# A change to a kernel

A Trainium2 kernel in raw Bass. Each change is traced through the code before it is run; then its result is given, and at the end why.

## The inputs

From the reference program:

~~~python
kernel_name = 'mk_gnn_preln_d4_gnn_r32_11d26d'
~~~

The reference program's inputs, by name, type and shape:

~~~text
x: float32 [3125, 128]
src: int32 [103125]
dst: int32 [103125]
edge_attr_32: float32 [103125, 32]
edge_weight: float32 [103125]
L0_gnn_W1: float32 [128, 288]
L0_gnn_b1: float32 [128]
L0_gnn_W2: float32 [128, 128]
L0_gnn_b2: float32 [128]
L0_gnn_Wu: float32 [128, 128]
L0_gnn_bu: float32 [128]
L0_gnn_gamma: float32 [128]
L0_gnn_beta: float32 [128]
L1_gnn_W1l: float32 [256, 128]
L1_gnn_W1r: float32 [256, 128]
L1_gnn_b1: float32 [256]
L1_gnn_W2l: float32 [48, 256]
L1_gnn_W2r: float32 [48, 256]
L1_gnn_b2: float32 [48]
L1_gnn_W3l: float32 [128, 48]
L1_gnn_W3r: float32 [128, 48]
L1_gnn_b3: float32 [128]
L2_gnn_Wl: float32 [3, 128, 128]
L2_gnn_bl: float32 [3, 128]
L2_gnn_Wr: float32 [3, 128, 128]
L3_gnn_W1: float32 [128, 128]
L3_gnn_b1: float32 [128]
L3_gnn_W2: float32 [128, 128]
L3_gnn_b2: float32 [128]
~~~

## The kernel

This version passes the check below. Parts that the changes do not touch are left out, as marked.

~~~python
import math
from contextlib import ExitStack
import concourse.bass as bass
from concourse import mybir
F32 = mybir.dt.float32
F16 = mybir.dt.float16
BF16 = mybir.dt.bfloat16
F8 = mybir.dt.float8e4
I32 = mybir.dt.int32
ALU = mybir.AluOpType
ACT = mybir.ActivationFunctionType
AX = mybir.AxisListType
P = 128
# ... lines 14 to 17 left out
NT = (N + P - 1) // P
# ... lines 19 to 31 left out
CP = EPAD // P
# ... lines 33 to 42 left out
UP = 2048.0
# ... lines 44 to 54 left out
A_KEY, A_LO, A_W1, A_W2 = range(4)
# ... lines 56 to 64 left out
GT = 4
G = (NT + GT - 1) // GT
# ... lines 67 to 78 left out
def tiles_of(c):
    return range(FIRST_TILE[c], FIRST_TILE[c + 1])
# ... lines 81 to 91 left out
def group_ap(dram, c):
    t0, t1 = tiles_of(c)[0], tiles_of(c)[-1] + 1
    return dram[t0 * P:t1 * P, :].rearrange("(t p) f -> p t f", p=P)
# ... lines 95 to 112 left out
KEPT = 256
def share_buffers(nc, d):
    top = Carver(d["arena"])
    top.at = H_FIRST - SHARED // 2
    for name, shape, dt in (
# ... lines 118 to 122 left out
            ("per_dst", [P, PAIR, 2, PCOLS], F32)):
# ... lines 124 to 146 left out
    before = [k for k in range(g % SLOTS_P, g + 1, SLOTS_P) if not SLOTS_P <= k < SLOTS_P + AHEAD_P]
# ... lines 148 to 160 left out
def prepare(nc, new, d):
    sb = d["carve"]
# ... lines 163 to 172 left out
    lo_i = early("lo_i", [P, CP], I32)
    low_i = early("low_i", [P, CP], I32)
    adj_rec = early("adj_rec", [P, CP, 4], F16)
# ... lines 176 to 178 left out
    before = early("before", [P, PARTS_OF_ROW, PWINS], F16)
# ... lines 180 to 198 left out
    b1 = one_strip(d, at + 3, 2 * KEPT + 2048, [P, D], F32)
# ... lines 200 to 206 left out
    sb.at = NT * ROW_T
# ... lines 208 to 210 left out
    sb.at = -(-(NT * ROW_T + (3 + 2) * QE) // 32) * 32
    hl = sb("pq_parts", [P, 3, GT, 2, 2, D], F16)
# ... lines 213 to 221 left out
    base_f = sb("band_base", [BR, BT], F32)
    x = d["x_all"]
    w_ab = sb("w_ab", [D, 2 * D], F32)
    w_c = sb("w_c", [ED, D], F32)
    w_sq = sb("w_sq", [D, 3 * D], F32)
    stats = sb("stats", [P, NT, 6], F32)
# ... lines 228 to 233 stand in the diff
    assert sb.at <= H_FIRST - SHARED // 2
    def in_spans(row):
        return row.rearrange("p (q e) -> p q e", e=SPAN)
    dst_in, edges_in, w_in, blocks_in = new("dst_in"), new("edges_in"), new("wab_in"), new("blocks_in")
    x_in = [new(f"x_in{c}") for c in range(G)]
# ... lines 239 to 248 left out
    per_dst_ready, zeroed, w_squared, w_sums, w_rooted = (new("per_dst_ready"), new("zeroed"), new("w_squared"),
                                                          new("w_sums"), new("w_rooted"))
    varied, stded, normed, h_ready = new("varied"), new("stded"), new("normed"), new("h_ready")
    ht_psum, ht_sb, pq_psum = new("ht_psum"), new("ht_sb"), new("pq_psum")
    p_out, q_out, parts_hi, parts_lo = new("p_out"), new("q_out"), new("parts_hi"), new("parts_lo")
    h_stored, pq_stored, phl_stored = new("h_stored"), *([new(f"{name}_stored{k}") for k in range(3)]
# ... lines 255 to 269 stand in the diff
        return psum[:, 2 + 2 * (c % 2):4 + 2 * (c % 2), :].rearrange("p b f -> p (b f)")[
            :, 0:len(tiles_of(c)) * 2 * D].rearrange("p (t a f) -> p t a f", a=2, f=D)
    def sync(sp):
        for dst, src in ((dst_i, d["dst"][0:EPAD]), (nxt_i, d["dst"][1:EPAD + 1])):
            sp.dma_start(dst, src.rearrange("(p q e) -> p q e", p=P, e=SPAN)).then_inc(dst_in, 16)
        sp.dma_start(src_i[:, :], d["src"][0:EPAD].rearrange("(p c) -> p c", p=P)).then_inc(edges_in, 16)
        sp.dma_start(w_sb, d["w"][0:EPAD].rearrange("(p q e) -> p q e", p=P, e=SPAN)).then_inc(edges_in, 16)
        for c in range(G):
            t = slice(tiles_of(c)[0], tiles_of(c)[-1] + 1)
            sp.dma_start(x[:, t], group_ap(d["x"], c)).then_inc(x_in[c], 16)
            if c == 1:
                sp.dma_start(w_ab[:, 0:D], d["L0_W1"][0:D, :]).then_inc(w_in, 16)
                sp.dma_start(w_ab[:, D:2 * D], d["L0_W1"][D:2 * D, :]).then_inc(w_in, 16)
                sp.dma_start(w_c[:, :], d["L0_W1"][2 * D:2 * D + ED, :]).then_inc(w_in, 16)
                sp.dma_start(b1[:, :], d["L0_b1"].rearrange("(a f) -> a f", a=1).broadcast_to([P, D])
                             ).then_inc(w_in, 16)
        for k in range(2):
            sp.dma_start(w_c2[k * ED:(k + 1) * ED, :], d["L0_W1"][2 * D:2 * D + ED, :]).then_inc(w_c_in, 16)
# ... lines 288 to 293 stand in the diff
        sp.dma_start(d["adj_rec"][EPAD:EPAD + P, :], zeros[:, 0:2].bitcast(F16)).then_inc(adj_stored, 16)
        sp.dma_start(d["QHL"][0:EDGE, :], zeros[0:EDGE, 0:P].bitcast(F16)).then_inc(stored, 16)
        for c in range(G):
            t = slice(tiles_of(c)[0], tiles_of(c)[-1] + 1)
            n, k = len(tiles_of(c)), c % 3
            if c == 3:
                sp.wait_ge(start_cols, 1)
                for q in range(2):
                    sp.dma_start(ea[:, q], d["ea_quads"][q]).then_inc(ea_in[q], 16)
            if c == 5:
# ... lines 304 to 311 stand in the diff
            sp.dma_start(group_ap(d["Q"], c), pq[:, k, 0:n, 1]).then_inc(pq_stored[k], 16)
            sp.dma_start(group_ap(d["h0"], c), x[:, t]).then_inc(h_stored, 16)
        sp.wait_ge(adj_stored, 32)
        sp.wait_ge(h_stored, 16 * G)
        for k in range(3):
            sp.wait_ge(pq_stored[k], 48 * len(range(k, G, 3)))
        sp.wait_ge(stored, 16 * 2)
    def gpsimd(pool):
# ... lines 320 to 338 left out
        nc.gpsimd.iota(band_no[:, :], [[0, 1]], base=-2 * ED, channel_multiplier=1,
                       allow_small_or_imprecise_dtypes=True).then_inc(agg_cleared, 1)
        nc.gpsimd.iota(iota_band[:, :], [[1, BAND]], base=0, channel_multiplier=0,
                       allow_small_or_imprecise_dtypes=True).then_inc(agg_cleared, 1)
        nc.gpsimd.iota(iota_lo[:, :], [[1, P]], base=0, channel_multiplier=0,
                       allow_small_or_imprecise_dtypes=True).then_inc(agg_cleared, 1)
        nc.gpsimd.iota(iota_key[:, :], [[1, PKEY]], base=0, channel_multiplier=0,
                       allow_small_or_imprecise_dtypes=True).then_inc(agg_cleared, 1)
        nc.gpsimd.memset(minus_most[:, :], -COUNT_MOST).then_inc(agg_cleared, 1)
        nc.gpsimd.memset(d["agg_all"][:, :], 0.0).then_inc(agg_cleared, 1)
# ... lines 349 to 355 left out
        for col in range(PCOLS):
            nc.gpsimd.indirect_dma_start(
                rows[:, col].rearrange("p e k -> p (e k)"), None, d["adj_rec"],
# ... lines 359 to 361 left out
        nc.gpsimd.tensor_copy(node_side[0:2 * ED, :, :], w_parts[:, :].rearrange(
            "p (a f) -> p a f", a=1).broadcast_to([2 * ED, BANDS_HELD, 2 * D])).then_inc(sides, 1)
        for k in range(3):
            pool.wait_ge(phl_stored[k], 16 * len(range(k, G, 3)))
        pool.wait_ge(src_of_ready, 2)
    def vector(dve):
# ... lines 368 to 376 left out
            for q in range(PARTS_OF_ROW):
                last = nc.vector.tensor_scalar(before[:, q, :], first[:, :], begins[:, q:q + 1], None, ALU.is_gt)
            last.then_inc(begun, 1)
        def edge_fields():
            dve.wait_ge(edges_in, 32)
            nc.vector.tensor_scalar(in_spans(low_i[:, :]), dst_i, WRAP - 1, None, ALU.bitwise_and)
# ... lines 383 to 393 stand in the diff
                                                in1=in_spans(adj_rec[:, :, A_W1]), op0=ALU.mult,
                                                op1=ALU.subtract))
            dve.sem_inc(adj_recs, 1)
        def starts():
            dve.wait_ge(rows_in, 16 * PCOLS)
            for col in range(PCOLS):
# ... lines 400 to 406 left out
            dve.sem_inc(start_cols, 1)
            nc.vector.tensor_copy(start_i[:, :], start_col[:, 0:PCOLS]).then_inc(pair_starts, 1)
        def bands():
# ... lines 410 to 418 left out
            for i in range(BT):
                last = nc.vector.tensor_scalar(rel_b[:, i], dst_b[:, i], base_f[:, i:i + 1], None, ALU.subtract)
            step(last)
            dve.sem_inc(rel_ready, 1)
        def add_bias(c):
            n, k = len(tiles_of(c)), c % 3
            dve.wait_ge(pq_psum, c + 1)
            if c >= 3:
                dve.wait_ge(pq_stored[k], 48 * (c // 3))
                dve.wait_ge(phl_stored[k], 16 * (c // 3))
            rows_of_b = b1[:, :].rearrange("p (a f) -> p a f", a=1).broadcast_to([P, n, D])
            nc.vector.tensor_tensor(pq[:, k, 0:n, 1], product_of(c)[:, :, 1], rows_of_b, ALU.add
                                    ).then_inc(q_out, 1)
        def low_parts(c):
            n, k = len(tiles_of(c)), c % 3
            dve.wait_ge(parts_hi, c + 1)
            for a in range(2):
                last = nc.vector.scalar_tensor_tensor(
                    out=hl[:, k, 0:n, a, 1], in0=pq[:, k, 0:n, a], scalar=S_MSG, in1=hl[:, k, 0:n, a, 0],
                    op0=ALU.mult, op1=ALU.subtract)
            last.then_inc(parts_lo, 1)
        def row_lengths():
            dve.wait_ge(ends_psum, 1)
            step(nc.vector.tensor_tensor(length, psum[:, 7, 0:PCOLS], start_col[:, 0:PCOLS], ALU.subtract))
            dve.sem_inc(start_cols, 1)
# ... lines 444 to 446 left out
        def row_fields():
# ... lines 448 to 453 left out
            step(nc.vector.tensor_scalar(past, past, OUTSIDE, base[:, 0:1], ALU.mult, ALU.subtract))
            dve.wait_ge(pair_rows, 16 * PCOLS)
            step(nc.vector.tensor_tensor(rows[:, :, :, A_KEY], rows[:, :, :, A_KEY], past, ALU.add))
            dve.sem_inc(rows_keyed, 1)
        def spread(c):
# ... lines 459 to 462 left out
            for t in tiles_of(c):
                last = nc.vector.bn_aggr(mv[:, t, :], stats[:, t, :])
            last.then_inc(varied, 1)
        def low_weights():
            dve.wait_ge(w_hi, 1)
            nc.vector.scalar_tensor_tensor(out=w_parts[:, D:2 * D], in0=w_c2[:, :], scalar=S_W,
                                           in1=w_parts[:, 0:D], op0=ALU.mult, op1=ALU.subtract
                                           ).then_inc(w_split, 1)
        def ea_low(q):
            dve.wait_ge(hi_done, q + 1)
            nc.vector.scalar_tensor_tensor(out=ea_lo[:, q], in0=ea[:, q], scalar=S_EA, in1=ea_hi[:, q],
                                           op0=ALU.mult, op1=ALU.subtract).then_inc(lo_done, 1)
# ... lines 475 to 522 left out
    def scalar(act):
        def copy_p(c):
            n, k = len(tiles_of(c)), c % 3
            act.wait_ge(q_out, c + 1)
            if c >= 3:
                act.wait_ge(pq_stored[k], 48 * (c // 3))
                act.wait_ge(phl_stored[k], 16 * (c // 3))
            nc.scalar.copy(pq[:, k, 0:n, 0], product_of(c)[:, :, 0]).then_inc(p_out, 1)
        def high_parts(c):
# ... lines 532 to 546 stand in the diff
            if c >= 2:
                act.wait_ge(pq_psum, c - 1)
            nc.scalar.copy(hT[:, c % 2, 0:n * P], psum[:, c % 2, 0:n * P]).then_inc(ht_sb, 1)
        def ea_high(q):
            act.wait_ge(ea_in[q], 16)
            nc.scalar.activation(ea_hi[:, q], ea[:, q], ACT.Copy, scale=S_EA).then_inc(hi_done, 1)
            if q:
                act.wait_ge(squared, q)
            nc.scalar.activation(ea_trash[:, :], ea[:, q], ACT.Square, accum_out=ea_sq[:, q:q + 1]
# ... lines 556 to 561 stand in the diff
        copy_ht(0)
        for c in range(G):
            if c + 3 < G:
                rooted(c + 3)
            if c + 2 < G:
                relued(c + 2)
            if c + 1 < G:
# ... lines 569 to 577 stand in the diff
        ea_high(1)
        act.wait_ge(w_sums, 1)
        nc.scalar.activation(norms[:, 0:3 * D], psum[:, 6, 0:3 * D], ACT.Sqrt).then_inc(w_rooted, 1)
        half = BLOCKS // 2
        act.wait_ge(block_psum, 2)
        for i in range(2):
            at = slice(i * half, (i + 1) * half)
            nc.scalar.copy(d["rel_of"][:, at, :], psum[:, 2 + i, 0:half].rearrange(
                "p (a e) -> p a e", e=1).broadcast_to([P, half, 2])).then_inc(rel_of_ready, 1)
        for col in range(0, PCOLS, 2):
            act.wait_ge(field_psum, col + 1)
            m = min(P, J * PAIRS - col * P)
            nc.scalar.copy(d["fields"][:, :, col * P:col * P + m, :], twice(psum[:, 4 + col % 4, :], m)
                           ).then_inc(field_act, 1)
    def tensor(pe):
# ... lines 593 to 599 left out
        def transposes(c):
            pe.wait_ge(h_ready, c + 1)
# ... lines 602 to 650 left out
                else:
                    pe.wait_ge(field_act, (col - 4) // 2 + 1)
            for k in range(4):
                last = nc.tensor.matmul(psum[:, 4 + col % 4, k * P:(k + 1) * P], rows[:, col, :, k],
                                        ident_h[:, :], start=True, stop=True)
            last.then_inc(field_psum, 1)
    d.update(
        rows=rows, past=past, w_slot=w_slot, w_half=w_half, bad=bad, bad_rows=bad_rows, dst_i=dst_i, nxt_i=nxt_i,
        w_sb=w_sb, rel_b=rel_b, out_of=out_of, length=length, sums=sums, out_sum=out_sum, most=most, norms=norms,
        b1_rows=b1, per_dst=per_dst, per_dst_ready=per_dst_ready, agg_cleared=agg_cleared, sides=sides,
        w_rooted=w_rooted, field_act=field_act, field_dve=field_dve, rel_of_ready=rel_of_ready, h_stored=h_stored, w_in=w_in)
    return sync, gpsimd, vector, scalar, tensor
def edge_pass(nc, new, d, prepared):
    NS, NPRE, NAB = 3, 2, BANDS_HELD
    prepare_sync, prepare_gpsimd, prepare_vector, prepare_scalar, prepare_tensor = prepared
    with ExitStack() as ctx:
        carve = d["carve"]
        carve.at = -(-NT * NCOL // 2 // 32) * 32
        sb = carve
# ... lines 670 to 689 left out
        last = sb("flag_parts", [P, 8], F32)
# ... lines 691 to 707 left out
        hot_t, hot_ds = new("hot_t"), new("hot_ds")
# ... lines 709 to 767 left out
        with nc.Block() as block:
# ... lines 769 to 862 left out
            def _(pool):
                prepare_gpsimd(pool)
                def gather(g):
# ... lines 866 to 871 left out
                    for k in range(blocks_of(g)):
                        b = g * MB + k
                        nc.gpsimd.indirect_dma_start(
                            slot_of(d, g)[:, k, :], None, d["PHL"],
# ... lines 876 to 879 left out
            def _(dve):
# ... lines 881 to 895 left out
                def pair_hots(r):
# ... lines 897 to 904 left out
                    nc.vector.tensor_tensor(in_twos(hot_lo[:, u]), every_row(row_lo, PAIRS), field(A_LO, P),
# ... lines 906 to 916 left out
                def low_parts(g):
# ... lines 918 to 921 left out
                    nc.vector.scalar_tensor_tensor(out=msg_lo[:, g % 2, 0:n], in0=pre_of(g), scalar=0.0,
                                                   in1=msg_hi[:, g % 2, 0:n], op0=ALU.max,
                                                   op1=ALU.subtract).then_inc(cut, 1)
# ... lines 925 to 933 left out
                def ea_low(q):
# ... lines 935 to 938 left out
                    nc.vector.scalar_tensor_tensor(out=ea_lo[:, k], in0=ea[:, k], scalar=S_EA, in1=ea_hi[:, k],
                                                   op0=ALU.mult, op1=ALU.subtract).then_inc(lo_done, 1)
# ... lines 941 to 953 left out
                def degrees():
# ... lines 955 to 959 left out
                    dve.sem_inc(degrees_read, 1)
# ... lines 961 to 968 left out
                def update(t):
# ... lines 970 to 975 left out
                    dve.sem_inc(u_read, 1)
# ... lines 977 to 981 left out
                def residual(t):
# ... lines 983 to 985 left out
                    step(nc.vector.tensor_scalar(y[:, :], y[:, :], y_mv[:, 0:1], y_std[:, 0:1], ALU.subtract, ALU.mult))
# ... lines 987 to 989 left out
                    dve.sem_inc(x_ready, 1)
                    step(nc.vector.bn_stats(x_stats[:, :], x[:, k]))
                    nc.vector.bn_aggr(x_mv[:, :], x_stats[:, :]).then_inc(x_varied, 1)
                def normalise(t):
                    dve.wait_ge(x_rooted, t + 1)
                    step(nc.vector.reciprocal(x_std[:, :], x_std[:, :]))
                    nc.vector.tensor_scalar(v[:, :], x[:, t % 2], x_mv[:, 0:1], x_std[:, 0:1], ALU.subtract, ALU.mult
                                            ).then_inc(v_given, 1)
                def low_of_tile(t):
                    dve.wait_ge(hi_parts, t + 1)
                    nc.vector.tensor_tensor(parts.of(1, t), v[:, :], parts.of(0, t), ALU.subtract
                                            ).then_inc(lo_parts_made, 1)
                def count_bad():
# ... lines 1003 to 1007 left out
                    dve.sem_inc(flagged, 1)
                def most_of_attributes():
# ... lines 1010 to 1012 left out
                    dve.sem_inc(flagged, 1)
# ... lines 1014 to 1028 left out
                per_dst, bad, bad_rows = d["per_dst"], d["bad"], d["bad_rows"]
# ... lines 1030 to 1045 left out
                def degrees_of_rows():
                    linked(nc.vector.reduce_sum(sums[:, 2], w_half, axis=AX.X))
                    nc.vector.tensor_scalar(per_dst[:, 0, 0], sums[:, 1], 1 / UP, None, ALU.mult)
                    nc.vector.tensor_copy(per_dst[:, 0, 1], sums[:, 0])
                    nc.vector.tensor_tensor(per_dst[:, 1, 1], d["length"], sums[:, 0], ALU.subtract)
                    linked(nc.vector.tensor_tensor(sums[:, 3], sums[:, 2], sums[:, 1], ALU.subtract))
                    nc.vector.tensor_scalar(per_dst[:, 1, 0], sums[:, 3], 1 / UP, None, ALU.mult
                                            ).then_inc(d["per_dst_ready"], 1)
# ... lines 1054 to 1062 left out
                def most_of_weights():
                    dve.wait_ge(d["w_rooted"], 1)
                    dve.wait_ge(d["w_in"], 64)
                    b1 = d["b1_rows"]
                    for a in range(3):
                        nc.vector.reduce_max(most[:, a:a + 1], norms[:, a * D:(a + 1) * D], axis=AX.X)
                    linked(nc.vector.scalar_tensor_tensor(out=norms[:, 3 * D:4 * D], in0=b1, scalar=-1.0, in1=b1,
# ... lines 1070 to 1086 left out
                def left_over(s):
# ... lines 1088 to 1106 left out
                        bad_order()
                    if s in (15, 16):
                        bad_weights(s - 15)
                    if 17 <= s < 17 + PARTS_OF_ROW:
                        sum_bad(s - 17)
                    if s == 17 + PARTS_OF_ROW:
                        sum_all_bad()
                dve.wait_ge(d["agg_cleared"], 6)
                dve.wait_ge(d["rel_of_ready"], 2)
                dve.wait_ge(d["field_act"], len(range(0, PCOLS, 2)))
                dve.wait_ge(d["field_dve"], len(range(1, PCOLS, 2)))
                nc.vector.memset(last[:, :], 0.0).then_inc(cleared, 1)
                hold_rows()
                hots(0)
                pair_hots(0)
                for s in range(MG + LAST):
                    if s == FOLD + 1:
                        dve.wait_ge(fold_read, 2)
# ... lines 1125 to 1160 left out
            def _(act):
                prepare_scalar(act)
                def ea_high(q):
# ... lines 1164 to 1167 left out
                    nc.scalar.activation(ea_hi[:, k], ea[:, k], ACT.Copy, scale=S_EA).then_inc(hi_done, 1)
# ... lines 1169 to 1175 left out
                def relu(g):
# ... lines 1177 to 1180 left out
                    nc.scalar.activation(msg_hi[:, g % 2, 0:n], pre_of(g), ACT.Relu).then_inc(relued, 1)
                def matrix_out(r):
                    if r >= 3:
                        act.wait_ge(aw_stored[r % 3], 16 * (r // 3))
                    for j in range(UNITS):
# ... lines 1186 to 1192 left out
                        nc.scalar.activation(over_of[:, 0:n * PKEY].rearrange("p (t a) -> p t a", t=NT),
                                             third_of(r, j, 0), ACT.Relu, bias=minus_most[:, 0:1],
                                             accum_out=over[:, unit:unit + 1]).then_inc(counted, 1)
                        nc.scalar.activation(columns_of_unit(
                            aw_out[:, r % 3, :].rearrange("p (t n) -> p t n", t=NT), j), third_of(r, j, 1), ACT.Copy,
                            scale=1 / UP).then_inc(halves_out, 1)
                def keep_folded():
                    act.wait_ge(folded, 1)
                    nc.scalar.copy(w2u[:, :], psum[:, 7, 0:D]).then_inc(fold_read, 1)
                    nc.scalar.copy(b2u[:, :], psum[:, 7, D:2 * D]).then_inc(fold_read, 1)
# ... lines 1203 to 1205 left out
                def root_y(t):
                    act.wait_ge(y_varied, t + 1)
                    nc.scalar.activation(y_std[:, :], y_mv[:, 1:2], ACT.Sqrt, bias=d["eps"][:, 0:1]).then_inc(y_rooted, 1)
                def root_x(t):
                    act.wait_ge(x_varied, t + 1)
                    nc.scalar.activation(x_std[:, :], x_mv[:, 1:2], ACT.Sqrt, bias=d["eps"][:, 0:1]).then_inc(x_rooted, 1)
                def high_of_tile(t):
                    act.wait_ge(v_given, t + 1)
                    nc.scalar.activation(v[:, :], v[:, :], ACT.Relu, scale=parts.up).then_inc(v_relued, 1)
                    act.wait_ge(v_relued, t + 1)
                    nc.scalar.copy(parts.of(0, t), v[:, :]).then_inc(hi_parts, 1)
# ... lines 1217 to 1240 left out
            def _(pe):
# ... lines 1242 to 1288 left out
                def turn_degrees():
                    pe.wait_ge(d["per_dst_ready"], 1)
                    for a in range(PAIR):
                        done = nc.tensor.transpose(psum[0:2 * PCOLS, 7, a * P:(a + 1) * P],
                                                   d["per_dst"][:, a].rearrange("p q c -> p (q c)"), d["ident"][:, :])
# ... lines 1294 to 1312 left out
                pe.wait_ge(d["sides"], 1)
# ... lines 1314 to 1335 left out
def crowded_records(nc, new, d):
# ... lines 1337 to 1345 left out
    loaded, made, built, stored = new("r_loaded"), new("r_made"), new("r_built"), new("r_stored")
    def sync(sp):
# ... lines 1348 to 1350 left out
        sp.dma_start(d["records"].rearrange("(p c) k -> p c k", p=P), rec[:, :, :]).then_inc(stored, 16)
        sp.dma_start(d["dst_row"].rearrange("(p c) -> p c", p=P), dst_f[:, :]).then_inc(stored, 16)
        sp.wait_ge(stored, 32)
    def vector(dve):
# ... lines 1355 to 1366 left out
        dve.sem_inc(built, 1)
    return sync, vector
def crowded_edge_pass(nc, new, d):
    R = -(-E // BLK)
    STEPS = 10
    def sb(name, shape, dt):
        return d["carve"]("any_" + name, shape, dt)
# ... lines 1374 to 1400 left out
    block_done, cleared, stored, out_free = sem("block_done"), sem("cleared"), sem("stored"), sem("out_free")
    dve_step, pace = sem("dve_step"), sem("pace")
    def await_count(eng, sem, count):
        eng.wait_ge(sem, count)
        eng.sem_inc(pace, 1)
    def sync(sp):
        sp.dma_start(rhs[0:ED, :], d["L0_W1"][2 * D:2 * D + ED, :]).then_inc(w_in, 16)
        sp.wait_ge(w_in, 16)
        sp.sem_inc(out_free, 1)
        with sp.Fori(0, J) as j:
# ... lines 1411 to 1421 left out
            sp.dma_start(d["counts"][bass.ds(j, 1)].rearrange("a p k -> p (a k)"),
                         matrix[:, 0]).then_inc(stored, 16)
            sp.dma_start(d["aw"][bass.ds(j, 1)].rearrange("a p k -> p (a k)"),
                         matrix[:, 1]).then_inc(stored, 16)
            sp.dma_start(d["agg"][:, bass.ds(j * W, W)], agg_win[:, :]).then_inc(stored, 16)
            sp.dma_start(d["deg"][:, bass.ds(j * W, W)], deg_win[:, :]).then_inc(stored, 16)
            await_count(sp, stored, (j + 1) * 64)
            sp.sem_inc(out_free, 1)
    def gpsimd(pool):
# ... lines 1431 to 1450 left out
        pool.sem_inc(block_done, 1)
    def vector(dve):
        def block_of(j, n):
# ... lines 1454 to 1463 left out
            link(nc.vector.tensor_tensor(rest, w, wts[:, :, 0], ALU.subtract))
            link(nc.vector.tensor_copy(wts[:, :, 1], rest))
            nc.vector.tensor_copy(w3[:, 1], wts[:, :, 1])
            link(nc.vector.tensor_tensor(rest, rest, wts[:, :, 1], ALU.subtract))
# ... lines 1468 to 1476 left out
            link(nc.vector.tensor_scalar(key[:, :], row[:, :, 0:2], key0[:, bass.ds(j, 1)], None,
                                         ALU.subtract))
# ... lines 1479 to 1485 left out
            dve.sem_inc(hots, 1)
# ... lines 1487 to 1491 left out
            dve.sem_inc(relued, 1)
# ... lines 1493 to 1541 left out
class Norm:
    def __init__(self, nc, new, sb, name):
        self.nc = nc
        self.stats = sb(name + "_stats", [P, GT, 6], F32)
        self.mv = sb(name + "_mv", [P, GT, 2], F32)
        self.std = sb(name + "_std", [P, GT], F32)
        self.varied, self.rooted = new(name + "_varied"), new(name + "_rooted")
    def on_vector(self, dve, link, out, x, c):
# ... lines 1550 to 1553 left out
        for i in range(n):
            last = nc.vector.bn_aggr(self.mv[:, i, :], self.stats[:, i, :])
# ... lines 1556 to 1558 left out
        for i in range(n):
            last = nc.vector.tensor_scalar(out[:, i, :], x[:, i, :], self.mv[:, i, 0:1], self.std[:, i:i + 1],
                                           ALU.subtract, ALU.mult)
        return last
    def on_scalar(self, act, eps, c):
        n = len(tiles_of(c))
        act.wait_ge(self.varied, c + 1)
        self.nc.scalar.activation(self.std[:, 0:n], self.mv[:, 0:n, 1], ACT.Sqrt,
                                  bias=eps[:, 0:1]).then_inc(self.rooted, 1)
# ... lines 1568 to 1585 left out
class Split:
    def __init__(self, nc, new, name, v, parts, squares=None, trash=None):
# ... lines 1588 to 1591 left out
    def on_scalar(self, act, c):
# ... lines 1593 to 1595 left out
        self.nc.scalar.activation(v, v, ACT.Relu, scale=self.parts.up).then_inc(self.relued, 1)
        act.wait_ge(self.relued, c + 1)
        self.nc.scalar.copy(self.parts.of(0, tiles), v).then_inc(self.hi, 1)
        if self.squares is not None:
            for i, t in enumerate(tiles_of(c)):
                if t:
                    act.wait_ge(self.squared, t)
                self.nc.scalar.activation(self.trash[:, :], v[:, i, :], ACT.Square, scale=self.parts.down,
                                          accum_out=self.squares[:, t:t + 1]).then_inc(self.squared, 1)
    def on_vector(self, dve, c):
# ... lines 1606 to 1610 left out
        self.nc.vector.tensor_tensor(self.parts.of(1, tiles), v, self.parts.of(0, tiles),
                                     ALU.subtract).then_inc(self.done, 1)
        dve.wait_ge(self.done, c + 1)
def crowded_tail(nc, new, d):
    SLOTS = 3
    d["carve"].at = 0
    def sb(name, shape, dt):
        return d["carve"]("any_" + name, shape, dt)
# ... lines 1619 to 1638 left out
    y_ready, x_ready, normed = new("t_y"), new("t_x"), new("t_normed")
# ... lines 1640 to 1665 left out
    def sync(sp):
        def store_x(c):
            sp.wait_ge(x_ready, c + 1)
            sp.dma_start(group_ap(d["x1"], c), x[:, c % SLOTS, 0:len(tiles_of(c))]).then_inc(
                x_stored[c % SLOTS], 16)
        sp.wait_ge(cleared, 1)
        last = NT - 1
# ... lines 1673 to 1684 left out
        for c in range(G + 1):
            if c < G:
                m, slot = len(tiles_of(c)), c % SLOTS
                if c >= SLOTS:
                    sp.wait_ge(normed, c - SLOTS + 1)
                    sp.wait_ge(x_stored[slot], 16 * (c // SLOTS))
                sp.dma_start(h0[:, slot, 0:m], group_ap(d["h0"], c)).then_inc(node_in[slot], 16)
                sp.dma_start(x[:, slot, 0:m], group_ap(d["x"], c)).then_inc(node_in[slot], 16)
# ... lines 1693 to 1713 left out
    def scalar(act):
# ... lines 1715 to 1717 left out
        nc.scalar.copy(w2u[:, :], psum[:, 1, 0:D]).then_inc(fold_sb, 1)
        nc.scalar.copy(biases[0:1, :], psum[0:1, 2, 0:D]).then_inc(fold_sb, 1)
# ... lines 1720 to 1725 left out
    def vector(dve):
# ... lines 1727 to 1742 left out
        def sum_and_norm(c):
# ... lines 1744 to 1750 left out
            dve.sem_inc(y_ready, 1)
            norm_y.on_vector(dve, link, y, y, c).then_inc(y_normed, 1)
        sum_and_norm(0)
        for c in range(G):
# ... lines 1755 to 1759 left out
            dve.sem_inc(normed, 1)
            dve.sem_inc(split.given, 1)
            split.on_vector(dve, c)
    return gpsimd, sync, tensor, scalar, vector
def crowded_layer(nc, new, d):
# ... lines 1765 to 1768 left out
    add_rows, load_nodes, update, root, normalise = crowded_tail(nc, new, d)
# ... lines 1770 to 1773 left out
    def sync(sp):
        d["crowded"]["SP"] = sp.value_load(flag, min_val=0, max_val=1)
        with sp.If(d["crowded"]["SP"] >= 1):
            write_records(sp)
            sp.sem_inc(records_kept, 1)
            load_blocks(sp)
            sp.sem_inc(sums_kept, 1)
# ... lines 1781 to 1814 left out
class Layer:
    def __init__(self, nc, new, d, name, ctx, parts):
        self.nc, self.d, self.name, self.ctx, self.parts = nc, d, name, ctx, parts
        self.new = lambda n: new(name + "_" + n)
# ... lines 1819 to 1825 left out
    def sb(self, name, shape, dt):
        return self.ctx.enter_context(self.nc.sbuf_tensor(self.name + "_" + name, shape, dt))
# ... lines 1828 to 1844 left out
    def load_counts(self, pool):
        every = slice(0, NT)
        copy = h_copy(self.d)
        with pool.If(self.d["crowded"]["Pool"] >= 1):
            self.nc.gpsimd.memset(copy, 0.0).then_inc(self.h_copied, 1)
            pool.wait_ge(self.h_copied, 1)
            self.nc.gpsimd.tensor_tensor(copy[:, :, 0:self.parts.width], self.parts.of(0, every),
# ... lines 1852 to 1875 left out
    def copy_sums(self, act, c):
# ... lines 1877 to 1880 left out
        self.nc.scalar.activation(self.aggT[0:rows, c % 2, 0:n], self.psum[0:rows, 0, 0:n], ACT.Copy,
                                  scale=self.parts.down_of(rows)).then_inc(self.agg_sb, 1)
    def transpose_h(self, pe, c):
        transpose_parts(self.nc, self.d, self.parts, pe, c, self.ht_psum, self.ht_sb)
    def copy_ht(self, act, c):
# ... lines 1886 to 1889 left out
        self.nc.scalar.activation(self.hT[0:rows, c % 2, 0:n], self.psum[0:rows, 1, 0:n], ACT.Copy,
                                  scale=self.parts.down_of(rows)).then_inc(self.ht_sb, 1)
# ... lines 1892 to 1900 left out
def wide_layer(nc, new, d, crowded):
    with ExitStack() as ctx:
# ... lines 1903 to 1921 left out
        with nc.Block() as block:
# ... lines 1923 to 1999 left out
            def _(act):
                crowded_scalar(act)
                def high(c):
                    n, tiles = len(tiles_of(c)), slice(tiles_of(c)[0], tiles_of(c)[-1] + 1)
                    act.wait_ge(given, c + 1)
                    nc.scalar.copy(out.of(0, tiles), v[:, 0:n, :]).then_inc(hi, 1)
                def relu(c):
# ... lines 2007 to 2010 left out
                    for k in range(2):
                        last = nc.scalar.activation(h1T[:, c % 2, k, 0:n], psum[:, 2 + 2 * (c % 2) + k, 0:n], ACT.Relu,
                                                    bias=b1_col[:, k:k + 1])
# ... lines 2014 to 2030 left out
            def _(dve):
# ... lines 2032 to 2044 left out
                def cut(c):
# ... lines 2046 to 2052 left out
                    nc.vector.tensor_tensor(out.of(1, tiles), v[:, 0:n, :], out.of(0, tiles),
                                            ALU.subtract).then_inc(done, 1)
# ... lines 2055 to 2069 left out
                def reach_of_second():
# ... lines 2071 to 2073 left out
                    dve.sem_inc(bounds_read, 1)
                    link(nc.vector.tensor_tensor(bounds[:, 1], bounds[:, 1], b2_abs[:, :], ALU.add))
                    for k, scale in enumerate((d["scale_y"], d["scale_h2"])):
                        link(nc.vector.reduce_max(scale[:, 1:2], bounds[:, k], axis=AX.X))
                        link(nc.vector.tensor_scalar(scale[:, 1:2], scale[:, 1:2], 1e-30, 1 / F16_ROOM, ALU.max, ALU.mult))
                        link(nc.vector.reciprocal(scale[:, 0:1], scale[:, 1:2]))
# ... lines 2080 to 2088 left out
def late_layers(nc, new, d):
# ... lines 2090 to 2092 left out
    with ExitStack() as ctx:
        def sb(name, shape, dt):
            return ctx.enter_context(nc.sbuf_tensor("late_" + name, shape, dt))
# ... lines 2096 to 2109 left out
        w, bias = sb("w", [P, 2, 2, D], F32), sb("bias", [P, 2, D], F32)
# ... lines 2111 to 2139 left out
        x_in, x_ready, x_stored, normed = sem("x_in"), sem("x_ready"), sem("x_stored"), sem("normed")
# ... lines 2141 to 2154 left out
        with nc.Block() as block:
            @block.sync
            def _(sp):
                def load_weights(k):
                    s, number = k % 2, k - 2
                    if k == OUT:
# ... lines 2161 to 2164 left out
                        sp.dma_start(bias[:, s], d["L1_b3"].rearrange("(a f) -> a f", a=1).broadcast_to([P, D])
# ... lines 2166 to 2171 left out
                    sp.dma_start(bias[:, s], d["L2_bl"][number:number + 1, :].broadcast_to([P, D])).then_inc(w_in[s], 16)
# ... lines 2173 to 2176 left out
                def load_x(source, c, i):
                    if i >= 1:
                        sp.wait_ge(x_stored, 16 * i)
                        sp.wait_ge(normed, i)
                    sp.dma_start(x[:, 0:len(tiles_of(c))], group_ap(source, c)).then_inc(x_in, 16)
                def store_x(target, c, i):
                    sp.wait_ge(x_ready, i + 1)
                    sp.dma_start(group_ap(target, c), x[:, 0:len(tiles_of(c))]).then_inc(x_stored, 16)
# ... lines 2185 to 2208 left out
            def _(pool):
                copy = h_copy(d)
                every = slice(0, NT)
                with pool.If(d["crowded"]["Pool"] >= 1):
                    for k in range(LL):
# ... lines 2214 to 2216 left out
                        nc.gpsimd.memset(copy, 0.0).then_inc(h_copied, 1)
                        pool.wait_ge(h_copied, 2 * k + 1)
                        nc.gpsimd.tensor_tensor(copy[:, :, 0:takes[k].width], takes[k].of(0, every),
# ... lines 2220 to 2232 left out
                pool.wait_ge(normed, 2 * G)
                for i, c in enumerate(order[G:]):
# ... lines 2235 to 2237 left out
                    pool.dma_start(x[:, 0:m], group_ap(d["x3"], c)).then_inc(x3_in, 16)
                    pool.wait_ge(x3_ready, i + 1)
                    if c < G - 1:
                        pool.dma_start(group_ap(d["out"], c), x[:, 0:m]).then_inc(out_stored, 16)
# ... lines 2242 to 2434 left out
            def _(act):
                def sums_out(n):
# ... lines 2437 to 2441 left out
                    if k > NARROW:
                        act.wait_ge(ht_psum, n - G + 1)
                        nc.scalar.activation(hT[0:rows, n % 2, 0:nodes], psum[0:rows, 1, 0:nodes], ACT.Copy,
                                             scale=parts.down_of(rows)).then_inc(ht_sb, 1)
                    act.wait_ge(summed, n + 1)
                    nc.scalar.activation(aggT[0:rows, n % 2, 0:width], psum[0:rows, SUM_BANK[n % 2], 0:width], ACT.Copy,
                                         scale=parts.down_of(rows)).then_inc(agg_sb, 1)
# ... lines 2449 to 2482 left out
                def copy_t(m):
# ... lines 2484 to 2487 left out
                    nc.scalar.activation(wide_hT[m % 2][:, 0:nodes], psum[:, (1, 7)[m % 2] if m < G else 1, 0:nodes],
                                         ACT.Copy, scale=gives[LAST].down if m < G else 1.0).then_inc(ht3_sb, 1)
                def copy_sums(n):
# ... lines 2491 to 2495 left out
                    nc.scalar.copy(aggT[:, n % 2, 0:m], psum[:, 0, 0:m]).then_inc(agg3_sb, 1)
# ... lines 2497 to 2516 left out
                for c in range(G + 2):
# ... lines 2518 to 2521 left out
                    if 1 <= c <= G:
                        n = len(tiles_of(c - 1))
                        act.wait_ge(combined3, c)
                        nc.scalar.activation(out[:, 0:n], out[:, 0:n], ACT.Relu).then_inc(relued3, 1)
# ... lines 2526 to 2528 left out
            def _(dve):
                link = linker(dve, dve_sem)
                dinv = d["dinv"]
                def head(k):
# ... lines 2533 to 2538 left out
                    rows, scale = bias[:, k % 2], scales[k]
# ... lines 2540 to 2545 left out
                    link(nc.vector.reduce_max(scale[:, 1:2], bound[:, 0], axis=AX.X))
                    link(nc.vector.tensor_scalar(scale[:, 1:2], scale[:, 1:2], 1e-30, 1 / F16_ROOM, ALU.max, ALU.mult))
                    nc.vector.reciprocal(scale[:, 0:1], scale[:, 1:2]).then_inc(scaled, 1)
                def narrow(n):
# ... lines 2550 to 2556 left out
                    dve.sem_inc(combined, 1)
                    dve.sem_inc(split[NARROW].given, 1)
                    split[NARROW].on_vector(dve, c)
                def give_normed(k, c, m):
                    link(norm[k].on_vector(dve, link, v[:, 0:m], x[:, 0:m], c))
                    dve.sem_inc(normed, 1)
                def widen(n):
                    c = n % G
                    m = len(tiles_of(c))
                    rows = bias[:, OUT % 2].rearrange("p (a f) -> p a f", a=1).broadcast_to([P, m, D])
# ... lines 2567 to 2577 left out
                    dve.sem_inc(combined, 1)
                    dve.sem_inc(x_ready, 1)
                    give_normed(OUT, c, m)
                    dve.sem_inc(split[OUT].given, 1)
                    split[OUT].on_vector(dve, c)
                def combine_normed(n):
                    k, c = n // G, n % G
                    m, t0 = len(tiles_of(c)), tiles_of(c)[0]
                    dve.wait_ge(rooted, n - 2 * G + 1)
                    link(nc.vector.tensor_tensor(s_agg[:, 0:m], s_agg[:, 0:m], d["eps_deg"][:, t0:t0 + m], ALU.max))
                    link(nc.vector.reciprocal(s_agg[:, 0:m], s_agg[:, 0:m]))
                    dve.wait_ge(u_psum, n + 1)
                    for i, t in enumerate(tiles_of(c)):
                        last = nc.vector.scalar_tensor_tensor(
                            out=v[:, i, :], in0=psum[:, 3, i * D:(i + 1) * D], scalar=s_h[:, t:t + 1],
                            in1=bias[:, k % 2], op0=ALU.mult, op1=ALU.add)
# ... lines 2594 to 2599 left out
                    dve.sem_inc(combined, 1)
                    if k == LAST:
                        dve.wait_ge(x_in, 16 * (G + c + 1))
                        link(nc.vector.tensor_tensor(x[:, 0:m], x[:, 0:m], v[:, 0:m], ALU.add))
                        dve.sem_inc(x_ready, 1)
                        give_normed(LAST, c, m)
                    dve.sem_inc(split[k].given, 1)
                    split[k].on_vector(dve, c)
                def scale(m):
# ... lines 2609 to 2614 left out
                def combine(n):
                    c, k = order[n], n // G
                    m, t0 = len(tiles_of(c)), tiles_of(c)[0]
# ... lines 2618 to 2620 left out
                    link(nc.vector.tensor_tensor(out[:, 0:m], psum[:, 2, 0:m * D].rearrange("p (t f) -> p t f", f=D),
                                                 g[k][:, t0:t0 + m], ALU.add))
# ... lines 2623 to 2627 left out
                    dve.sem_inc(combined3, 1)
# ... lines 2629 to 2639 left out
                for m in range(3):
                    scale(m)
                combine_normed(LL * G - 1)
                for m in range(3, G):
                    scale(m)
                for c in range(G + 1):
                    if c < G:
                        combine(c)
                    if c >= 1:
                        scale(G + c - 1)
                for c in range(G):
# ... lines 2651 to 2654 left out
                    dve.sem_inc(x3_ready, 1)
# ... lines 2656 to 2658 left out
        def new(name):
            held.append(nc.alloc_semaphore(name=name))
            return held[-1]
# ... lines 2662 to 2741 left out
def kernel(**inputs):
# ... lines 2743 to 2771 left out
    for name, shape in (("records", (EPAD, REC)), ("adj_rec", (EPAD + P, 4)), ("rel", (EPAD,)),
                        ("PHL", (NPAD, 2 * D)), ("QHL", (EDGE + NPAD, 2 * D)), ("dst_row", (EPAD,)), ("h0", (NPAD, D)), ("P", (NPAD, D)),
# ... lines 2774 to 2777 left out
        d[name] = nc.dram_tensor("dram_" + name, shape, F16 if name in ("adj_rec", "rel", "PHL", "QHL") else F32, kind="Internal").ap()
# ... lines 2779 to 2782 left out
~~~

## The check

Each version is built for the chip and then run in the instruction-level simulator with its race detector on. The run must end, and the outputs must be finite and agree with the reference within bounds. A version can fail by a data race, a semaphore race, a deadlock, NaN or inf, wrong values, a read of memory that it has not written, or a refusal by the build. The simulator fills memory that was never written with NaN and refuses most reads of bytes that still belong to an earlier tile.

## Change 1, to the kernel above

~~~diff
--- before.py
+++ after.py
@@ -228,6 +228,7 @@
     mv = sb("mv", [P, NT, 2], F32)
     std = sb("std", [P, NT], F32)
     rstd = sb("rstd", [P, NT], F32)
+    shift = sb("shift", [P, NT], F32)
     ones_h = sb("ones_h", [P, 1], F16)
     ea_trash = sb("ea_trash", [P, GE], F16)
     per_dst = d["s_per_dst"]
@@ -255,15 +256,13 @@
                                                          for name in ("pq", "phl"))
     agg_cleared, w_c_in, w_hi, w_split, src_of_ready, sides = (new("agg_cleared"), new("w_c_in"), new("w_hi"),
                                                                new("w_split"), new("src_of_ready"), new("sides"))
-    stored, rel_of_ready = new("prep_stored"), new("rel_of_ready")
+    stored, rel_of_ready, lo_bits, lo_cast = new("prep_stored"), new("rel_of_ready"), new("lo_bits"), new("lo_cast")
     def normalise(dve, step, c):
         t0, t1 = tiles_of(c)[0], tiles_of(c)[-1] + 1
         dve.wait_ge(stded, c + 1)
         step(nc.vector.reciprocal(rstd[:, t0:t1], std[:, t0:t1]))
-        for t in tiles_of(c):
-            last = nc.vector.tensor_scalar(x[:, t, :], x[:, t, :], mv[:, t, 0:1], rstd[:, t:t + 1],
-                                           ALU.subtract, ALU.mult)
-        last.then_inc(normed, 1)
+        nc.vector.scalar_tensor_tensor(out=shift[:, t0:t1], in0=mv[:, t0:t1, 0], scalar=-1.0, in1=rstd[:, t0:t1],
+                                       op0=ALU.mult, op1=ALU.mult).then_inc(normed, 1)
     def twice(bank, m):
         return bank.rearrange("p (k e o) -> p k e o", k=4, o=1)[:, :, 0:m, :].broadcast_to([P, 4, m, 2])
     def product_of(c):
@@ -288,6 +287,7 @@
         for out, src in ((dst_b, d["dst"][0:EPAD]), (src_b, d["src"])):
             sp.dma_start(out[:, :, :], src.rearrange("(i p e) -> p i e", p=BR, e=P)).then_inc(blocks_in, 16)
         sp.wait_ge(adj_recs, 1)
+        sp.wait_ge(lo_cast, 1)
         sp.dma_start(d["adj_rec"][0:EPAD, :].rearrange("(p c) k -> p c k", p=P), adj_rec[:, :, :]
                      ).then_inc(adj_stored, 16)
         sp.wait_ge(zeroed, 1)
@@ -304,8 +304,6 @@
                 sp.wait_ge(rel_ready, 1)
                 sp.dma_start(d["rel"].rearrange("(i p e) -> p i e", p=BR, e=P), rel_b[:, :, :]).then_inc(stored, 16)
             sp.wait_ge(parts_lo, c + 1)
-            sp.dma_start(group_ap(d["PHL"], c), hl[:, k, 0:n, 0].rearrange("p t q f -> p t (q f)")
-                         ).then_inc(phl_stored[k], 16)
             sp.dma_start(group_ap(d["QHL"][EDGE:EDGE + NPAD, :], c),
                          hl[:, k, 0:n, 1].rearrange("p t q f -> p t (q f)")).then_inc(pq_stored[k], 16)
             sp.dma_start(group_ap(d["P"], c), pq[:, k, 0:n, 0]).then_inc(pq_stored[k], 16)
@@ -383,11 +381,11 @@
             nc.vector.tensor_scalar(in_spans(adj_rec[:, :, A_W1]), w_sb, UP, None, ALU.mult)
             nc.vector.tensor_scalar(lo_i[:, :], src_i[:, :], P - 1, None, ALU.bitwise_and)
             step(nc.vector.tensor_scalar(hi_i[:, :], src_i[:, :], 7, None, ALU.logical_shift_right))
+            dve.sem_inc(lo_bits, 1)
             dve.wait_ge(rows_psum, 1)
             step(nc.vector.tensor_scalar(row_of[:, :], psum[:, 7, 0:PCOLS], 1.0, 0.0, ALU.subtract, ALU.max))
             nc.vector.tensor_copy(row_i[:, :], row_of[:, :]).then_inc(rows_ready, 1)
         def adj_fields():
-            nc.vector.tensor_copy(adj_rec[:, :, A_LO], lo_i[:, :])
             nc.vector.scalar_tensor_tensor(out=adj_rec[:, :, A_KEY], in0=low_i[:, :], scalar=float(NT),
                                            in1=hi_i[:, :], op0=ALU.mult, op1=ALU.add)
             step(nc.vector.scalar_tensor_tensor(out=in_spans(adj_rec[:, :, A_W2]), in0=w_sb, scalar=UP,
@@ -532,15 +530,22 @@
             n, k = len(tiles_of(c)), c % 3
             act.wait_ge(p_out, c + 1)
             nc.scalar.activation(hl[:, k, 0:n, :, 0], pq[:, k, 0:n], ACT.Copy, scale=S_MSG).then_inc(parts_hi, 1)
+        def store_p(c):
+            n, k = len(tiles_of(c)), c % 3
+            act.wait_ge(parts_lo, c + 1)
+            nc.scalar.dma_start(group_ap(d["PHL"], c), hl[:, k, 0:n, 0].rearrange("p t q f -> p t (q f)")
+                                ).then_inc(phl_stored[k], 16)
         def rooted(c):
             t0, n = tiles_of(c)[0], len(tiles_of(c))
             act.wait_ge(varied, c + 1)
             nc.scalar.activation(std[:, t0:t0 + n], mv[:, t0:t0 + n, 1], ACT.Sqrt,
                                  bias=d["eps"][:, 0:1]).then_inc(stded, 1)
         def relued(c):
-            t0, n = tiles_of(c)[0], len(tiles_of(c))
             act.wait_ge(normed, c + 1)
-            nc.scalar.activation(x[:, t0:t0 + n], x[:, t0:t0 + n], ACT.Relu).then_inc(h_ready, 1)
+            for t in tiles_of(c):
+                last = nc.scalar.activation(x[:, t, :], x[:, t, :], ACT.Relu, bias=shift[:, t:t + 1],
+                                            scale=rstd[:, t:t + 1])
+            last.then_inc(h_ready, 1)
         def copy_ht(c):
             n = len(tiles_of(c))
             act.wait_ge(ht_psum, c + 1)
@@ -556,6 +561,8 @@
                                  ).then_inc(squared, 1)
         rooted(0)
         rooted(1)
+        act.wait_ge(lo_bits, 1)
+        nc.scalar.copy(adj_rec[:, :, A_LO], lo_i[:, :]).then_inc(lo_cast, 1)
         relued(0)
         rooted(2)
         relued(1)
@@ -569,9 +576,12 @@
                 copy_ht(c + 1)
             copy_p(c)
             high_parts(c)
+            if c:
+                store_p(c - 1)
             if c == 3:
                 act.wait_ge(w_c_in, 32)
                 nc.scalar.activation(w_parts[:, 0:D], w_c2[:, :], ACT.Copy, scale=S_W).then_inc(w_hi, 1)
+        store_p(G - 1)
         nc.scalar.activation(w_sq[:, 0:2 * D], w_ab[:, :], ACT.Square)
         nc.scalar.activation(w_sq[0:ED, 2 * D:3 * D], w_c[:, :], ACT.Square).then_inc(w_squared, 1)
         ea_high(0)
~~~

### Trace

1. The hunks in order.
 - `prepare`: adds `shift` [P, NT] F32 in the carver after `rstd`; `ones_h` and `ea_trash` move up.
 - New semaphores `lo_bits`, `lo_cast`. `normalise` no longer writes x; it writes `shift` = -mean*rstd, incrementing `normed`.
 - `sync`: adds a wait on `lo_cast` before the adj_rec store, and removes the PHL store from the group loop.
 - `edge_fields`: adds an increment of `lo_bits` after the hi_i step. `adj_fields`: loses the A_LO copy.
 - `scalar`: adds `store_p` (PHL store, `phl_stored`), a per-tile `relued` with pointer scale and bias, the A_LO cast before `relued(0)`, `store_p(c - 1)` in the loop and `store_p(G - 1)` after it.

2. Arithmetic of the new norm. Old: relu((x - mean)*rstd). New: `in0=mv[:, t0:t1, 0], scalar=-1.0, in1=rstd`, both ops mult, gives -mean*rstd. ACT then forms relu(x*rstd + shift), which is `func(scale * in + bias)` as the Trainium skill's ScalarE page states. For x = 3, mean = 1, rstd = 0.5 both give 1. Only fp32 rounding differs. Scale and bias are [P,1] F32 slices, which that page allows as pointer operands. `mv[:, t0:t1, 0]` and `rstd[:, t0:t1]` are both [P, n], as is the output. Values and shapes agree.

3. Is rstd complete before the next DVE instruction reads it? The VectorE page warns that same-engine read-after-write needs a semaphore. The reciprocal is wrapped in `step(...)`. Its body is among the left-out lines, but the old tensor_scalar needed the same completed rstd, and `step` is used elsewhere just ahead of a dependent read or a `sem_inc`. mv comes from bn_aggr, whose last instruction increments `varied`; ACT waits `varied, c + 1`, increments `stded`, and DVE waits `stded, c + 1`. Ordered.

4. ACT reads x, rstd and shift in `relued(c)` after `act.wait_ge(normed, c + 1)`. The increment sits on the shift write itself. rstd precedes it through the step. x came by DMA under `x_in[c]`; DVE's spread reads it before varied(c), and varied leads to stded(c) and normed(c). So load and bn_stats reads both lie before ACT's in-place write. Each tile is written once, and the last activation increments `h_ready` on a FIFO engine. For c = 0, normed >= 1; middle c = 5, normed >= 6; last c = G-1, normed >= G: one increment per normalise call. Counts match. The h0 store still follows `parts_lo, c + 1`, downstream of h_ready through PE, copy_ht, add_bias, copy_p and high_parts.

5. The removed PHL store on SP. Its wait `sp.wait_ge(parts_lo, c + 1)` stays for QHL; `store_p` has its own copy of it. `pq_stored[k]` gets QHL, P and Q: 48 per trip, equal to `48 * (c // 3)` and the final wait. `phl_stored[k]` still gets 16 per trip, so Pool's `16 * len(range(k, G, 3))` is met: c = 0..G-2 are stored inside the loop by trips 1..G-1, and G-1 by the trailing call. Nothing is dropped or doubled.

6. Can hl be overwritten while PHL still reads it? Slot k is reused at c = 3. `copy_p(3)` waits `phl_stored[0] >= 16`, and so does `add_bias(3)` on DVE; high_parts(3) follows copy_p(3) through `p_out`, and low_parts(3) follows through `parts_hi`. The store reads the high part made by ACT; `parts_lo` follows `parts_hi`, so the activation has completed. No WAR or RAW gap.

7. Does moving the store deadlock ACT? At c = 3, slot 0 needs store_p(0), issued in trip 1. In general store_p(c-3) is issued in trip c-2, two trips before copy_p(c) waits for it. In trip c, `store_p(c - 1)` waits `parts_lo >= c`, which needs low_parts(c-1), which needs `parts_hi >= c`, incremented in the previous trip. By that point ACT has already issued rooted(c+3), relued(c+2), copy_ht(c+1), copy_p(c), high_parts(c). A cycle would require DVE to place before low_parts(c-1) something waiting on a later ACT instruction, such as normalise(c+4). For the trailing `store_p(G - 1)`, it would take ea_low(0) or a w_squared consumer ahead of low_parts(G-1). The DVE calling order is left out; no printed line makes such a cycle.

8. The A_LO cast. lo_i is written by tensor_scalar, then `step` on hi_i, then `dve.sem_inc(lo_bits, 1)`. The same shape appears in `bands`: loop writes, `step(last)`, `dve.sem_inc(rel_ready, 1)`. ACT waits lo_bits >= 1 and copies int32 to F16: values are 0..127 after the mask by P - 1, exact in F16. Destination is SBUF, so the PSUM narrow-write rule does not apply. The Trainium skill does not list ACT's integer inputs; no printed rule refuses them.

9. Does the cast collide with DVE writes to adj_rec? DVE writes A_KEY, A_W1 and A_W2, each a 2-byte field at stride 8 bytes; ACT writes field 1 only. Bytes are disjoint. `fields` is similarly filled by ACT for even columns, with a `field_dve` counterpart for odd ones. The store now waits both `adj_recs` and `lo_cast`, so all four fields are present. The SP wait precedes the only printed store of these rows.

10. Could something overwrite lo_i or adj_rec while ACT uses them? Both are `early` buffers and may share space with later ones. ACT's read precedes relued(0) in its strict FIFO, hence h_ready(0) and every later hl or pq write. Anything loaded by SP in its group loop follows the lo_cast wait. The exact overlay is left out.

11. Does waiting on lo_bits stall early? ACT has issued rooted(0) and rooted(1), so DVE can pass normalise(0) and normalise(1) first. A normalise(2) ahead of edge_fields would close a cycle, since rooted(2) comes after the cast. lo_bits is raised before DVE waits `rows_psum`, so PE's part is outside this chain; edges_in is loaded ahead of any SP wait. DVE's order is unseen.

12. Space: at least NT*4 bytes under `assert sb.at <= H_FIRST - SHARED // 2`. H_FIRST is not printed; the total cannot be formed. Growth is at least one word per tile. `shift` itself is fully written per group before reading. Edge-pass DVE writes after `rel_of_ready` and `field_act` come after ACT has finished all relued calls.

13. Forecast: no printed line shows a failure. The riskiest new access is ACT's cast into adj_rec beside DVE's writes, closed for the store by `sp.wait_ge(lo_cast, 1)`; the hidden DVE order leaves a modest risk of a deadlock, and the unseen overlay a smaller one of a race. The version is expected to pass.

Verdict before the run: it passes the check (chance of passing: 75 in 100).

### Result

The version failed with a data race.

~~~text
RaceCondition: Single-core race (core 0)
WRITE(arena) without proper synchronization with prior op READ(arena) that updates phl_stored0 to 48, but this WRITE only waited on phl_stored0 >= 32. The prior op is SDMA packets on HWDGE queue of Activation (qActDynamicHW) engines 0,1,2,3,4,5,6,7,8,9,10,11,12,13,14,15 (#6 on engine 0).
Prior Instruction I-10127 : ACT DMACopy wait:S[parts_lo]>=7 out=[dt.float16@dram_PHL_set+720896:[[256, 128], [32768, 3], [1, 256]]] in=[dt.float16@arena_set+49440:[[78400, 128], [512, 3], [1, 256]]] queue=qActDynamicHW mode=Copy oob_is_err=True cce_op=AluOpType.bypass single_packet=False ant_dge_precooked=True  update:S[phl_stored0]+=16
Current Instruction I-4324 : DVE TensorTensor out=[dt.float16@arena_set+49440:[[78400, 128], [1, 256]]] in=[dt.float16@psum_set+7936:[[8192, 128], [0, 4], [1, 64]], dt.float16@rel_of_set:[[1632, 128], [2, 4], [0, 32], [1, 2]]] op=AluOpType.is_equal  update:S[hot_ds]++1
~~~

## Trying a fix

The prior read is the PHL store on ACT's queue: `parts_lo` >= 7 makes it c = 6, slot 0, and it raises `phl_stored0` to 48. The current write is DVE's edge-pass one-hot, at the same arena offset 49440. DVE's `add_bias(6)` waited for 16 * (6 // 3) = 32, which covers c = 0 and 3 only. Step 6 checked reuse of slot 0 by the groups, not by the edge pass. Before hots(0), DVE waits on `rel_of_ready` and `field_act`, which ACT raises without awaiting its last stores. On SP the read preceded later stores of the same rings, whose completion was awaited; likely that ordered DVE too. Moving the store to `nc.scalar.dma_start` lost this. A repair must order all last PHL reads before edge-pass writes. Waiting on ACT after `store_p(G - 1)` covers ACT, and DVE through `rel_of_ready`; SP's tail may have the same gap and gets the wait as well.

~~~diff
--- before.py
+++ after.py
@@ -314,4 +314,5 @@
         for k in range(3):
             sp.wait_ge(pq_stored[k], 48 * len(range(k, G, 3)))
+            sp.wait_ge(phl_stored[k], 16 * len(range(k, G, 3)))
         sp.wait_ge(stored, 16 * 2)
     def gpsimd(pool):
@@ -583,4 +584,6 @@
                 nc.scalar.activation(w_parts[:, 0:D], w_c2[:, :], ACT.Copy, scale=S_W).then_inc(w_hi, 1)
         store_p(G - 1)
+        for k in range(3):
+            act.wait_ge(phl_stored[k], 16 * len(range(k, G, 3)))
         nc.scalar.activation(w_sq[:, 0:2 * D], w_ab[:, :], ACT.Square)
         nc.scalar.activation(w_sq[0:ED, 2 * D:3 * D], w_c[:, :], ACT.Square).then_inc(w_squared, 1)
~~~

ACT now awaits 48 on `phl_stored0` and the full totals of the other two slots before it can raise `rel_of_ready`, so DVE's one-hot write follows the read. The totals equal those that Pool already awaits, and every store is issued before ACT's wait, so no new deadlock is visible. The remaining risk is a left-out writer in `prepare` that reuses `hl` before these waits, or a second fault around the cast or the new buffer. Chance of passing: 80 in 100.

The patched version passed the check.

By the printed code, ACT's wait, passed on through `rel_of_ready`, orders DVE's write after the store's read. The run, with both waits in place, agrees with this; it was not run on a chip. This cures the fault and keeps the change. It gives up the overlap of the last PHL stores with ACT's work from the `w_sq` squares on. Neither wait was tested alone, so the run does not show that SP's is needed: that SP later overwrites hl is a guess at left-out lines, as is the account of what ordered DVE before.

## Why change 1 failed

The deciding rule, from the Trainium skill's DMA page, is that only the full completion count shows that a DMA is done; issuing it shows nothing. Before the change, the PHL store preceded QHL, P, Q and h0 on SP's queue. Within one ring a later packet's write comes after an earlier packet's read, so a later SP completion, likely reaching DVE through left-out lines, covered the read of hl.

On a chip an overwrite could put wrong rows in PHL; that was not run.

The trace in hindsight. Step 12 went wrong: "Edge-pass DVE writes after `rel_of_ready` and `field_act` come after ACT has finished all relued calls." It followed ACT's compute and ignored the DMA that ACT now issues. `store_p(G - 1)` is queued before the activations that raise those semaphores, yet may still be reading hl.

Step 6 is the false one. It concluded "No WAR or RAW gap" from reuse between c and c + 3 alone, so the last store in each slot had no successor to test: the edge pass is the next writer. Step 5 found Pool's full-count wait without asking whether one reaches DVE.

The printed code gave the warning: `carve.at = -(-NT * NCOL // 2 // 32) * 32` hands the same carver to the edge pass, and the DVE waits printed just before `hots(0)` name no `phl_stored`. Step 13 named ACT's cast as the riskiest new access, where the store's read of hl was the one that failed, and put deadlock above a race; the patched version shows no deadlock in the simulator.

To carry over. When a DMA store moves to another engine's HWDGE queue, check every later writer of its source buffer, including the next phase that re-carves the arena, for a wait, its own or one passed on by another engine, on a full count that includes that store, or on the full count of a later DMA whose packets follow the store's on every ring that the store uses; the exception is a DMA whose write follows the store's read on the same ring for every byte that they share. A wait on later compute of the issuing engine does not by itself show that the DMA has finished reading.
